# A change to a kernel

A Trainium2 kernel in raw Bass for eight cores. Each change is traced through the code before it is run; then its result is given, and at the end why.

## The inputs

From the reference program:

~~~python
kernel_name = 'mk_conv_seq_d4_conv_nchw384_r4_48164e'
~~~

The reference program's inputs, by name, type and shape, before any split over the cores:

~~~text
x: float32 [16, 96, 16, 16]
L0_conv_norm1_w: float32 [96]
L0_conv_norm2_w: float32 [96]
L0_conv_w_qkv: float32 [96, 288]
L0_conv_b_qkv: float32 [288]
L0_conv_w_proj: float32 [96, 96]
L0_conv_b_proj: float32 [96]
L0_conv_w_mlp1: float32 [96, 384]
L0_conv_b_mlp1: float32 [384]
L0_conv_w_mlp2: float32 [384, 96]
L0_conv_b_mlp2: float32 [96]
L1_conv_weight: float32 [96, 1, 3, 3]
L1_conv_bias: float32 [96]
L2_conv_W1: float32 [8, 96]
L2_conv_W2_1: float32 [8, 12]
L2_conv_W2_2: float32 [8]
L2_conv_W3: float32 [8, 96]
L2_conv_Wfc: float32 [96, 24]
L3_conv_g1: float32 [96]
L3_conv_b1: float32 [96]
L3_conv_Wc: float32 [96, 16, 3, 3]
L3_conv_g2: float32 [96]
L3_conv_b2: float32 [96]
L3_conv_w_fc1: float32 [96, 384]
L3_conv_b_fc1: float32 [384]
L3_conv_w_fc2: float32 [384, 96]
L3_conv_b_fc2: float32 [96]
~~~

## The kernel

This version passes the check below. Parts that the changes do not touch are left out, as marked.

~~~python
from contextlib import ExitStack
import numpy as np
import concourse.bass as bass
from concourse import mybir
F32 = mybir.dt.float32
F32R = mybir.dt.float32r
I32 = mybir.dt.int32
ALU = mybir.AluOpType
ACT = mybir.ActivationFunctionType
AX = mybir.AxisListType
CORES = 8
BATCH, DIM, SIDE = 16, 96, 16
IMGS = BATCH // CORES
PIX = SIDE * SIDE
HEADS, WIN, SHIFT = 8, 8, 4
HD = DIM // HEADS
WTOK = WIN * WIN
WSIDE = SIDE // WIN
NWIN = WSIDE * WSIDE
HPAIRS = HEADS // 2
DVE_KEYS, ACT_KEYS = (4, 1), (1, 3)
HROWS = 32
OUTR = HPAIRS * HROWS
HID = 4 * DIM
MT = HID // 128
GROUPS = 6
GC = DIM // GROUPS
ITERS = 25
EPS = 1e-6
LN_EPS = 1e-5
TINY = 2.0 ** -60
INV_EPS = float(np.float32(1.0) / np.float32(EPS))
RANK = 8
GROWS = 32
PAIRS = GROUPS // 2
PCH = 2 * GC
SLOTS = 4
HALF = SLOTS * GC
BLK = SIDE // 2
OUTER = BLK + 1
PADW = SIDE + 2
BCOL = BLK * BLK
OCOL = OUTER * OUTER
PIXELS = [(r, c) for r in range(2) for c in range(2)]
NEAR = [(dy, dx) for dy in range(2) for dx in range(2)]
FACTOR_GROUPS = ((0, 1), (2, 3), (4, 5))
RATIO_GROUPS = ((0, 2), (1, 3), (4, 5))
FACTOR_PLACE = {g: (c, h) for c, pair in enumerate(FACTOR_GROUPS) for h, g in enumerate(pair)}
RATIO_PLACE = {g: (c, h) for c, pair in enumerate(RATIO_GROUPS) for h, g in enumerate(pair)}
FOUR, TWO = slice(0, 2), slice(2, 3)
PARTS = (FOUR, TWO)
PART_GROUPS = ((0, 1, 2, 3), (4, 5))
SCALE = float(HD) ** -0.5
UNROLL = ((0, SHIFT, SIDE - SHIFT), (SIDE - SHIFT, 0, SHIFT))
FIX = 2.0 ** -16
BOUND = 2.0 ** 15
WMIN = 2.0 ** -14
SQRT2 = float(np.float32(np.sqrt(2.0)))
LN_EXP_SET, SIGMOID_SET, GELU_SET = 6, 2, 10
V_N1, V_N2, V_BQ, V_BK, V_BV, V_BPROJ, V_BM2, V_L1B, V_G2, V_B2, V_BF2, V_W21 = range(12)
V_L1W = 12
V_W1 = V_L1W + 9
V_W3 = V_W1 + GROWS
V_BM1 = V_W3 + GROWS
V_BF1 = V_BM1 + MT
V_G1 = V_BF1 + MT
V_B1 = V_G1 + 1
V_HM = V_B1 + 1
V_PM = V_HM + GROWS
V_GS = V_PM + PAIRS
V_N = V_GS + 1
C_ID = 0
C_SLOT = C_ID + 128
C_RECROW = C_SLOT + 2 * PCH
C_RECCOL = C_RECROW + 128
C_COLMASK = C_RECCOL + 128
C_PLACE = C_COLMASK + PAIRS * GC
C_PLACEONE = C_PLACE + GC + GROUPS * PCH
C_BACK = C_PLACEONE + 3 * GC
C_HEADS = C_BACK + SLOTS * PCH
C_CENTRE = C_HEADS + HROWS
C_N = C_CENTRE + DIM
def shape_constants():
# ... lines 84 to 94 left out
    q = np.arange(2 * PCH)
    c[:, C_SLOT:C_SLOT + 2 * PCH] = slot[:, None] == q[None, :] // GC
    factor_chunk, factor_half = np.array([FACTOR_PLACE[g] for g in k // GC]).T
    ratio_chunk, ratio_half = np.array([RATIO_PLACE[g] for g in k // GC]).T
    c[0:DIM, C_RECROW:C_RECROW + 128] = (factor_half[:, None] == half) & (k[:, None] % GC == chan)
    c[0:DIM, C_RECCOL:C_RECCOL + 128] = ratio_half[:, None] == half
    q = np.arange(PAIRS * GC)
    c[0:DIM, C_COLMASK:C_COLMASK + PAIRS * GC] = (ratio_chunk[:, None] == q // GC) & (k[:, None] % GC == q % GC)
    for g in range(GROUPS):
        c[g * GC:g * GC + GC, C_PLACE + GC + g * PCH:C_PLACE + GC + g * PCH + GC] = np.eye(GC)
    c[0:DIM, C_PLACEONE + GC:C_PLACEONE + 2 * GC] = 1.0
    for s in range(SLOTS):
        c[:, C_BACK + s * PCH:C_BACK + s * PCH + PCH] = (slot[:, None] == s) & (half[:, None] * GC + chan[:, None] == np.arange(PCH))
    row = np.arange(HROWS)
    c[:, C_HEADS:C_HEADS + HROWS] = (p[:, None] // WTOK == row[None, :] // HD) | (row[None, :] >= 2 * HD)
    return v, c
def program(nc, t):
    ctx = ExitStack()
    with ctx:
        def sb(name, shape, dt=F32):
            return ctx.enter_context(nc.sbuf_tensor(name, shape, dt))
        image = [ctx.enter_context(nc.psum_tensor(f"image{j}", [128, PAIRS, 512], F32)) for j in range(IMGS)]
        bank = [image[i // PAIRS][:, i % PAIRS] for i in range(IMGS * PAIRS)]
        bank += [ctx.enter_context(nc.psum_tensor(f"sums{j}", [128, 512], F32))[:, :] for j in range(IMGS)]
# ... lines 119 to 122 left out
        w96 = sb("w96", [DIM, 2 * HID])
        w128 = sb("w128", [128, 2 * MT + 1, DIM])
        wfc = sb("wfc", [3 * GROWS, DIM])
        wm1, wf1 = w96[:, 0:HID], w96[:, HID:2 * HID]
        wm2, wf2, wproj = w128[:, 0:MT], w128[:, MT:2 * MT], w128[:, 2 * MT]
        ident = con[:, C_ID:C_ID + 128]
        slot_ones = con[:, C_SLOT:C_SLOT + 2 * PCH]
        head_ones = con[:, C_HEADS:C_HEADS + HROWS]
# ... lines 131 to 134 left out
        def place(g, c):
            at = C_PLACE + GC + g * PCH - c * GC
            return con[0:DIM, at:at + PCH]
        def place_sum(c):
            at = C_PLACEONE + GC - c * GC
            return con[0:DIM, at:at + PCH]
        def back(s):
            return con[:, C_BACK + s * PCH:C_BACK + s * PCH + PCH]
        def v(col, n=1, rows=DIM):
            return vec[0:rows, col:col + n]
        xw = sb("xw", [DIM, IMGS, PIX])
        x = sb("x", [DIM, IMGS, PIX])
# ... lines 147 to 158 left out
        ao = sb("ao", [OUTR, IMGS, PIX])
        hid = sb("hid", [128, IMGS, MT, PIX])
        x1 = sb("x1", [DIM, IMGS, PIX])
        qi = sb("qi", [DIM, IMGS, PIX], I32)
        qg = sb("qg", [DIM, IMGS, SIDE, SIDE])
# ... lines 164 to 198 left out
        yn = sb("yn", [DIM, IMGS, PIX])
        bf1 = sb("bf1", [128, MT])
        hid2 = sb("hid2", [128, IMGS, MT, PIX])
        out_t = sb("out_t", [DIM, IMGS, PIX])
        names = """ld_xw ld_x ld_vec ld_wqkv ld_wrow ld_con ld_w96 ld_w128 ld_wfc out_done mean_made vb_zero xq_zero tap w_tot
            ld_band
            a_sq a_var a_ln a_rs a_xn w_fold w_inv w_sums w_rec w_abs w_norm m1_fold
            b_qk b_kn b_qn b_v b_q b_kh b_kb b_ka b_kp b_va b_s b_mx b_sub b_exp b_pt b_pta b_ptd b_sums b_ln b_rs b_o b_ao b_pb b_pbs b_pr b_h
            c_sq c_var c_ln c_rs c_xn d_f1 d_g d_f2 d_x1 d_clip d_int d_gt d_qn d_hi d_lo diag_made
            f_c f_y f_pool g_mm g_cmb g_log g_lgs f_s
            h_c h_zc h_sq h_sq_act h_var h_ln h_rs h_g h_xm h_sum h_put h_s1 h_s1r h_nx h_init rec0 r0
            j_back j_z2 j_c j_sq j_var j_ln j_rs j_yn j_zb k_bias k_bf k_fold k_f1 k_g k_f2 k_out""".split()
        names += [f"{n}{j}" for j in range(IMGS) for n in """rec_four rec_two ln_four ln_two y_four y_two tu_four tu_two
            nu_four nu_two cv_four cv_two hp_four hp_two hsum lns hrec hn_four hn_two""".split()]
        S = {n: ctx.enter_context(nc.semaphore(n)) for n in names}
        block = ctx.enter_context(nc.Block())
        def tokens(w):
            return slice(w * WTOK, w * WTOK + WTOK)
        def full(a):
            return a[tuple(slice(None) for _ in a.shape)]
        def made_values(j, e):
            return bank[VAL[j]][64 * e:64 * e + 64, 0:NWIN * DIM // 2].rearrange("p (w g s) -> p w g s", w=NWIN, g=HPAIRS)
        def own_values(j, e):
            return vb[64 * e:64 * e + 64, j].rearrange("p w (g s) -> p w g s", g=HPAIRS)[:, :, :, e * HD:e * HD + HD]
        def pixels(tile, j):
            return tile[:, j].rearrange("p r c -> p (r c)")
        def half_parts(h):
            return slice(h * HALF, h * HALF + HALF)
        def parity(tile, j, row, col):
            return tile[:, j].rearrange("p (i r k c) -> p i r k c", r=2, k=BLK, c=2)[:, :, row, :, col]
        def outer(cols, dy, dx):
            return cols.rearrange("p (i k) -> p i k", i=OUTER)[:, dy:dy + BLK, dx:dx + BLK]
        def square(cols):
            return cols.rearrange("p (i k) -> p i k", i=BLK)
        def recon_of(j, chunks):
            return image[j][:, chunks, 0:OCOL]
        def corr_of(j, chunks):
            return image[j][:, chunks, 0:BCOL]
        QK, VAL, SCORE, PROB, OUT, SUMS, PROJ, WTOT = (0, 1), (2, 3), (4, 5, 6, 7), (0, 1, 2, 3), (4, 6), (5, 7), (0, 1), 6
        VAR_A, VAR_C = (6, 7), (0, 2)
        F1, F2 = ((1, 3, 4), (6, 7, 0)), (5, 6)
        TAPS, GATE, BIAS = (5, 4), 7, 5
        LN1, PUT, PUT_SUM = (3, 4), (5, 6), (7, 3)
        SUM = (6, 7)
        BACK, LN2 = (0, 3), (1, 4)
        K1, K2 = ((2, 0, 6), (5, 3, 7)), (1, 4)
        sums = [bank[SUM[j]][:, 0:BCOL] for j in range(IMGS)]
        def sums_over(j, chunks):
            return sums[j].unsqueeze(1).to_broadcast([128, chunks.stop - chunks.start, BCOL])
        def load_functions(act, which):
            act.add_instruction(mybir.InstLoadActFuncSet(act_func_set_id=which, name=nc.get_next_instruction_name(),
                                                         engine=mybir.EngineType.Activation))
        @block.sync
        def _(sp):
            def load(dst, src):
                sp.dma_start(full(dst), full(t[src])).then_inc(S["ld_" + src], 16)
            load(xw, "xw")
            load(vec, "vec")
            sp.wait_ge(S["ld_xw"], 16)
            sp.wait_ge(S["ld_wqkv"], 16)
            sp.wait_ge(S["ld_vec"], 16)
            load(wrow, "wrow")
            load(con, "con")
            load(band, "band")
            load(w128, "w128")
            load(x, "x")
            load(w96, "w96")
            load(wfc, "wfc")
            for j in range(IMGS):
                sp.wait_ge(S["k_out"], j + 1)
                sp.dma_start(t["out"][:, j], out_t[:, j]).then_inc(S["out_done"], 16)
            sp.wait_ge(S["out_done"], 32)
        @block.gpsimd
        def _(pool):
            nc.gpsimd.memset(vb[:, :, :, :], 0.0).then_inc(S["vb_zero"], 1)
            for tile in (xq_high, xq_low):
# ... lines 275 to 277 left out
            for j in range(IMGS):
                pool.wait_ge(S["b_kn"], j + 1)
                for h in range(DVE_KEYS[j] + ACT_KEYS[j], HEADS):
                    nc.gpsimd.tensor_scalar(kb[:, j, h, :], ks[:, j, :], v(V_BK), v(V_HM + h), ALU.add, ALU.mult).then_inc(S["b_kp"], 1)
            pool.wait_ge(S["ld_con"], 16)
            pool.wait_ge(S["w_inv"], 1)
            nc.gpsimd.tensor_scalar(wcol[:, :], col_mask, wsum[:, 1:2], 0.0, ALU.mult, ALU.add).then_inc(S["w_sums"], 1)
            nc.gpsimd.tensor_scalar(wpair[:, :], v(V_PM, PAIRS), wsum[:, 1:2], 0.0, ALU.mult, ALU.add).then_inc(S["w_sums"], 1)
            pool.wait_ge(S["w_rec"], 1)
            for c in range(PAIRS):
                pool.wait_ge(S["w_abs"], 2 * c + 2)
                w_in = band[:, 1, c].rearrange("p n o -> p (n o)")
                at = PAIRS * GC + c
                nc.gpsimd.tensor_scalar(w_in, w_in, wrec[:, at:at + 1], 0.0, ALU.mult, ALU.add).then_inc(S["w_norm"], 1)
                w_out = band[:, 0, c].rearrange("p n (s o) -> p (n s) o", o=GC)
                nc.gpsimd.tensor_tensor(w_out, w_out, wrec[:, c * GC:c * GC + GC].unsqueeze(1)
                                        .to_broadcast([128, len(NEAR) * SLOTS, GC]), ALU.mult).then_inc(S["w_norm"], 1)
        @block.scalar
        def _(act):
            act.dma_start(full(wqkv), full(t["wqkv"])).then_inc(S["ld_wqkv"], 16)
            load_functions(act, LN_EXP_SET)
            def log_exp(y_out, src, bias, scale, logs, done, n):
                nc.scalar.activation(y_out, src, ACT.Ln, bias=bias).then_inc(S[logs], 1)
                act.wait_ge(S[logs], n)
                nc.scalar.activation(y_out, y_out, ACT.Exp, scale=scale).then_inc(S[done], 1)
# ... lines 303 to 306 left out
            def queries(j):
                act.wait_ge(S["b_qn"], j + 1)
                nc.scalar.activation(qs[:, j, :], qs[:, j, :], ACT.Identity, bias=v(V_BQ)).then_inc(S["b_q"], 1)
            def keys(j):
                act.wait_ge(S["b_kn"], j + 1)
                for h in range(DVE_KEYS[j], DVE_KEYS[j] + ACT_KEYS[j]):
                    nc.scalar.activation(kb[:, j, h, :], ks[:, j, :], ACT.Identity, scale=v(V_HM + h), bias=bk_heads[:, h:h + 1]
                                         ).then_inc(S["b_ka"], 1)
# ... lines 315 to 318 left out
            def exps(k):
                act.wait_ge(S["b_sub"], k + 1)
                nc.scalar.activation(sx[:, k], sx[:, k], ACT.Exp, scale=SCALE).then_inc(S["b_exp"], 1)
            def transposed(k):
                act.wait_ge(S["b_pt"], k + 1)
                nc.scalar.copy(pt[:, k].rearrange("p h n -> p (h n)"), bank[PROB[k]][:, :]).then_inc(S["b_pta"], 1)
            def values(j):
                act.wait_ge(S["b_v"], j + 1)
                for e in range(2):
                    nc.scalar.copy(own_values(j, e), made_values(j, e)).then_inc(S["b_va"], 1)
            def reciprocal_sums(j):
                act.wait_ge(S["b_sums"], j + 1)
                log_exp(rsum[:, j, :], bank[SUMS[j]][0:OUTR, 0:PIX], 0.0, -1.0, "b_ln", "b_rs", j + 1)
# ... lines 332 to 343 left out
            for j in range(IMGS):
                act.wait_ge(S["b_h"], j + 1)
                nc.scalar.square(sq[:, j, :], x[:, j, :]).then_inc(S["c_sq"], 1)
            for j in range(IMGS):
# ... lines 348 to 350 left out
            for j in range(IMGS):
                for m in range(MT):
                    act.wait_ge(S["d_f1"], j * MT + m + 1)
                    nc.scalar.activation(hid[:, j, m, :], bank[F1[j][m]][:, 0:PIX], ACT.Gelu, bias=v(V_BM1 + m, 1, 128)
                                         ).then_inc(S["d_g"], 1)
            load_functions(act, SIGMOID_SET)
            def high(j):
                act.wait_ge(S["d_qn"], (j + 1) * 4)
                act.wait_ge(S["xq_zero"], 2)
                nc.scalar.mul(xq_high[:, j, 1:1 + SIDE, 1:1 + SIDE], qn[:, j], FIX).then_inc(S["d_hi"], 1)
            high(0)
            high(1)
            def convolved(j):
                act.wait_ge(S["f_c"], j + 1)
                nc.scalar.activation(y[:, j], bank[TAPS[j]][0:DIM, 0:PIX], ACT.Identity,
                                     bias=l1b[:, 3:4], accum_out=pooled[:, 0, j:j + 1]).then_inc(S["f_y"], 1)
            def gated(j):
                act.wait_ge(S["g_lgs"], j + 1)
                nc.scalar.activation(zs[:, j], y[:, j], ACT.Sigmoid, bias=lgs[:, j:j + 1]
                                     ).then_inc(S["f_s"], 1)
# ... lines 371 to 380 left out
            def seed(i, j, part):
                chunks, tag = PARTS[part], ("four", "two")[part] + str(j)
                act.wait_ge(S["rec_" + tag], i)
                nc.scalar.activation(ry[:, j, chunks], recon_of(j, chunks), ACT.Ln, bias=TINY).then_inc(S["ln_" + tag], 1)
                act.wait_ge(S["ln_" + tag], i)
                nc.scalar.activation(ry[:, j, chunks], ry[:, j, chunks], ACT.Exp, scale=-1.0).then_inc(S["y_" + tag], 1)
            def inverse_sums(i, j):
                act.wait_ge(S[f"hsum{j}"], i + 1)
                nc.scalar.activation(sums[j], sums[j], ACT.Ln, bias=TINY).then_inc(S[f"lns{j}"], 1)
                act.wait_ge(S[f"lns{j}"], i + 1)
                nc.scalar.activation(sums[j], sums[j], ACT.Exp, scale=-1.0).then_inc(S[f"hrec{j}"], 1)
# ... lines 392 to 400 left out
            def centred_square(h):
                act.wait_ge(S["j_c"], h + 1)
                nc.scalar.square(sq2[:, h, :], bank[LN2[h]][0:DIM, 0:PIX]).then_inc(S["j_sq"], 1)
            def log_variance(h):
                act.wait_ge(S["j_var"], h + 1)
                nc.scalar.activation(sq2[:, h, :], bank[LN2[h]][0:DIM, PIX:2 * PIX], ACT.Ln, bias=LN_EPS).then_inc(S["j_ln"], 1)
            def inverse_deviation(h):
                act.wait_ge(S["j_ln"], h + 1)
                nc.scalar.activation(sq2[:, h, :], sq2[:, h, :], ACT.Exp, scale=-0.5).then_inc(S["j_rs"], 1)
# ... lines 410 to 416 left out
            for h in range(2):
                for m in range(MT):
                    act.wait_ge(S["k_f1"], h * MT + m + 1)
                    nc.scalar.activation(hid2[:, h, m, :], bank[K1[h][m]][:, 0:PIX], ACT.Gelu, bias=bf1[:, m:m + 1]
                                         ).then_inc(S["k_g"], 1)
        @block.vector
        def _(dve):
            link_sem = ctx.enter_context(nc.semaphore("dve_link"))
            count = [0]
            def link(ins):
                count[0] += 1
                ins.then_inc(link_sem, 1)
                dve.wait_ge(link_sem, count[0])
# ... lines 430 to 434 left out
            dve.wait_ge(S["ld_wqkv"], 16)
            nc.vector.tensor_scalar(wqkv[:, :], wqkv[:, :], v(V_N1), None, ALU.mult).then_inc(S["w_fold"], 1)
            dve.wait_ge(S["ld_wrow"], 16)
            link(nc.vector.scalar_tensor_tensor(out=wabs[:, :], in0=wrow[:, :], scalar=-1.0, in1=wrow[:, :], op0=ALU.mult, op1=ALU.max))
            link(nc.vector.tensor_reduce(wsum[:, 0:1], wabs[:, :], AX.X, ALU.add))
            link(nc.vector.tensor_scalar(wsum[:, 0:1], wsum[:, 0:1], EPS, None, ALU.max))
            nc.vector.reciprocal(wsum[:, 1:2], wsum[:, 0:1]).then_inc(S["w_inv"], 1)
            nc.vector.tensor_scalar(bk_heads[:, :], v(V_HM, HEADS), v(V_BK), None, ALU.mult).then_inc(S["b_kh"], 1)
            def scaled(j):
                dve.wait_ge(S["a_rs"], j + 1)
                dve.wait_ge(S["b_qk"], j + 1)
                for tile, at, done in ((ks, PIX, "b_kn"), (qs, 0, "b_qn")):
                    nc.vector.tensor_tensor(tile[:, j, :], bank[QK[j]][0:DIM, at:at + PIX], sq[:, j, :], ALU.mult).then_inc(S[done], 1)
            def keys(j):
                dve.wait_ge(S["b_kn"], j + 1)
                for h in range(DVE_KEYS[j]):
                    ins = nc.vector.tensor_scalar(kb[:, j, h, :], ks[:, j, :], v(V_BK), v(V_HM + h), ALU.add, ALU.mult)
                ins.then_inc(S["b_kb"], 1)
            def for_values(j):
                nc.vector.tensor_tensor(xn[:, j, :], xw[:, j, :], sq[:, j, :], ALU.mult).then_inc(S["a_xn"], 1)
# ... lines 455 to 460 left out
            def maxima(k):
                s3 = bank[SCORE[k]][:, :].rearrange("p (h n) -> p h n", h=HEADS)
                dve.wait_ge(S["b_s"], k + 1)
                nc.vector.tensor_reduce(mx[:, k, :], s3, AX.X, ALU.max).then_inc(S["b_mx"], 1)
                dve.wait_ge(S["b_mx"], k + 1)
                nc.vector.tensor_tensor(sx[:, k], s3, mx[:, k, :].unsqueeze(2).to_broadcast([128, HEADS, WTOK]),
                                        ALU.subtract).then_inc(S["b_sub"], 1)
# ... lines 468 to 471 left out
            def transposed(k):
                dve.wait_ge(S["b_pt"], k + 1)
                nc.vector.tensor_copy(pt[:, k].rearrange("p h n -> p (h n)"), bank[PROB[k]][:, :]).then_inc(S["b_ptd"], 1)
# ... lines 475 to 477 left out
            def absolute_weights(c, m):
                w = band[:, m, c].rearrange("p n o -> p (n o)").bitcast(I32)
                nc.vector.tensor_scalar(w, w, 0x7FFFFFFF, None, ALU.bitwise_and).then_inc(S["w_abs"], 1)
            def after(n):
                dve.wait_ge(S["tap"], n)
            def over_sums(j):
                dve.wait_ge(S["b_o"], j + 1)
                dve.wait_ge(S["b_rs"], j + 1)
                nc.vector.tensor_tensor(ao[:, j, :], bank[OUT[j]][0:OUTR, 0:PIX], rsum[:, j, :], ALU.mult).then_inc(S["b_ao"], 1)
            def attention_residual(j):
                dve.wait_ge(S["b_pr"], j + 1)
                nc.vector.scalar_tensor_tensor(out=x[:, j, :], in0=bank[PROJ[j]][0:DIM, 0:PIX], scalar=pbias[:, :],
                                               in1=x[:, j, :], op0=ALU.add, op1=ALU.add).then_inc(S["b_h"], 1)
            w9, absw, man, pw, up, sg = vec[0:DIM, V_L1W:V_L1W + 9], *(l1w[:, k, :] for k in range(5))
            nc.vector.scalar_tensor_tensor(out=absw, in0=w9, scalar=-1.0, in1=w9, op0=ALU.mult, op1=ALU.max).then_inc(S["tap"], 1)
            nc.vector.tensor_scalar(man, w9, 0.0, None, ALU.is_gt).then_inc(S["tap"], 1)
            nc.vector.tensor_scalar(sg, w9, 0.0, None, ALU.is_lt).then_inc(S["tap"], 1)
            dve.wait_ge(S["ld_band"], 16)
            absolute_weights(0, 1)
            after(3)
            nc.vector.tensor_scalar(absw, absw, WMIN, 1.0, ALU.max, ALU.min).then_inc(S["tap"], 1)
            nc.vector.tensor_tensor(sg, man, sg, ALU.subtract).then_inc(S["tap"], 1)
            absolute_weights(0, 0)
            after(5)
            nc.vector.tensor_scalar(l1i[:, 0, :], absw.bitcast(I32), 0x7FFFFF, 0x3F800000, ALU.bitwise_and, ALU.bitwise_or).then_inc(S["tap"], 1)
            nc.vector.tensor_scalar(l1i[:, 1, :], absw.bitcast(I32), 0x7F800000, None, ALU.bitwise_and).then_inc(S["tap"], 1)
            absolute_weights(1, 1)
            after(7)
            nc.vector.tensor_scalar(up, l1i[:, 0, :].bitcast(F32), SQRT2, 1.0, ALU.is_gt, ALU.add).then_inc(S["tap"], 1)
            dve.wait_ge(S["b_pb"], 1)
            nc.vector.tensor_tensor(pbias[:, :], bank[PROJ[0]][0:DIM, PIX:PIX + 1], v(V_BPROJ), ALU.add).then_inc(S["b_pbs"], 1)
            over_sums(0)
            after(8)
            nc.vector.tensor_tensor(pw, l1i[:, 1, :].bitcast(F32), up, ALU.mult).then_inc(S["tap"], 1)
            absolute_weights(1, 0)
            dve.wait_ge(S["ld_w96"], 16)
            nc.vector.tensor_scalar(wm1, wm1, v(V_N2), None, ALU.mult).then_inc(S["m1_fold"], 1)
            over_sums(1)
            dve.wait_ge(S["ld_x"], 16)
            dve.wait_ge(S["b_pbs"], 1)
            attention_residual(0)
            after(9)
            nc.vector.tensor_tensor(pw, pw, sg, ALU.mult).then_inc(S["tap"], 1)
            dve.wait_ge(S["k_bias"], 1)
            nc.vector.tensor_tensor(bf1[:, :], bank[BIAS][:, 0:MT], v(V_BF1, MT, 128), ALU.add).then_inc(S["k_bf"], 1)
            attention_residual(1)
            absolute_weights(2, 1)
            absolute_weights(2, 0)
            b0, b1, b2, b3 = (l1b[:, k:k + 1] for k in range(4))
            nc.vector.tensor_scalar(b0, v(V_L1B), -BOUND, BOUND - 1, ALU.max, ALU.min).then_inc(S["tap"], 1)
            dve.wait_ge(S["ld_con"], 16)
            for j in range(IMGS):
                dve.wait_ge(S["c_rs"], j + 1)
                nc.vector.tensor_tensor(xn[:, j, :], x[:, j, :], sq[:, j, :], ALU.mult).then_inc(S["c_xn"], 1)
            def diagonal(k):
                return nc.vector.tensor_scalar(diag[:, k, :], con[0:DIM, C_ID:C_ID + DIM], pw[:, k:k + 1], None, ALU.mult)
            after(11)
            nc.vector.tensor_scalar(l1bi[:, :], b0, 1.0 / FIX, None, ALU.mult).then_inc(S["tap"], 1)
            diagonal(0)
            after(12)
            nc.vector.tensor_scalar(b1, l1bi[:, :], FIX, None, ALU.mult).then_inc(S["tap"], 1)
            diagonal(1)
            after(13)
            nc.vector.tensor_tensor(b2, b1, b0, ALU.is_gt).then_inc(S["tap"], 1)
            diagonal(2)
            after(14)
            nc.vector.scalar_tensor_tensor(out=b3, in0=b2, scalar=-FIX, in1=b1, op0=ALU.mult, op1=ALU.add).then_inc(S["tap"], 1)
            for k in range(3, 9):
                ins = diagonal(k)
            ins.then_inc(S["diag_made"], 1)
            nc.vector.tensor_scalar(w2blk[:, :], v(V_HM, GROWS), v(V_W21), None, ALU.mult).then_inc(S["tap"], 1)
            def residual(j):
                dve.wait_ge(S["d_f2"], j + 1)
                nc.vector.scalar_tensor_tensor(out=x1[:, j, :], in0=bank[F2[j]][0:DIM, 0:PIX], scalar=v(V_BM2), in1=x[:, j, :],
                                               op0=ALU.add, op1=ALU.add).then_inc(S["d_x1"], 1)
            def clip(j):
                dve.wait_ge(S["d_x1"], j + 1)
                nc.vector.tensor_scalar(x1[:, j, :], x1[:, j, :], -BOUND, BOUND - 1, ALU.max, ALU.min).then_inc(S["d_clip"], 1)
            def to_int(j):
                dve.wait_ge(S["d_clip"], j + 1)
                nc.vector.tensor_scalar(qi[:, j, :], x1[:, j, :], 1.0 / FIX, None, ALU.mult).then_inc(S["d_int"], 1)
            def rounded_up(j):
                dve.wait_ge(S["d_int"], j + 1)
                nc.vector.scalar_tensor_tensor(out=pixels(qg, j), in0=qi[:, j, :], scalar=FIX, in1=x1[:, j, :], op0=ALU.mult, op1=ALU.is_gt
                                               ).then_inc(S["d_gt"], 1)
            def round_down(j, part):
                (r_from, r_to, rn), (c_from, c_to, cn) = UNROLL[part // 2], UNROLL[part % 2]
                rolled = slice(r_from, r_from + rn), slice(c_from, c_from + cn)
                dve.wait_ge(S["d_gt"], j + 1)
                nc.vector.tensor_tensor(qn[:, j, r_to:r_to + rn, c_to:c_to + cn],
                                        qi[:, j].rearrange("p (r c) -> p r c", r=SIDE)[:, *rolled], qg[:, j, *rolled], ALU.subtract
                                        ).then_inc(S["d_qn"], 1)
            def low(j):
                dve.wait_ge(S["d_hi"], j + 1)
                at = slice(1, 1 + SIDE)
                nc.vector.scalar_tensor_tensor(out=xq_low[:, j, at, at], in0=qn[:, j], scalar=FIX, in1=xq_high[:, j, at, at].bitcast(F32),
                                               op0=ALU.mult, op1=ALU.subtract).then_inc(S["d_lo"], 1)
            for step in (residual, clip, to_int, rounded_up):
                step(0)
            for part in range(4):
                round_down(0, part)
            for step in (residual, clip, to_int):
                step(1)
            low(0)
            rounded_up(1)
            for part in range(4):
                round_down(1, part)
            low(1)
            def first_reciprocal(c):
                dve.wait_ge(S["rec0"], 1)
                nc.vector.reciprocal(r0[:, c], image[0][:, c, 0:OCOL]).then_inc(S["r0"], 1)
            def extremes(j):
                dve.wait_ge(S["f_y"], j + 1)
                for n, op in enumerate((ALU.max, ALU.min)):
                    nc.vector.tensor_reduce(pooled[:, n + 1, j:j + 1], y[:, j], AX.X, op).then_inc(S["f_pool"], 1)
            def combined(j):
                dve.wait_ge(S["g_mm"], j + 1)
                nc.vector.tensor_scalar(cmb[:, j:j + 1], bank[GATE][0:3 * GROWS, j:j + 1], v(V_GS), None, ALU.mult).then_inc(S["g_cmb"], 1)
            def logits(j):
                dve.wait_ge(S["g_log"], j + 1)
                nc.vector.tensor_copy(lgs[:, j:j + 1], bank[GATE][0:DIM, 8 + j:9 + j]).then_inc(S["g_lgs"], 1)
            extremes(0)
            first_reciprocal(0)
            combined(0)
            first_reciprocal(1)
            logits(0)
            nc.vector.tensor_scalar(wf1, wf1, v(V_G2), None, ALU.mult).then_inc(S["k_fold"], 1)
            extremes(1)
            combined(1)
            logits(1)
            first_reciprocal(2)
            dve.wait_ge(S["h_c"], 2)
            nc.vector.tensor_copy(zc[:, :], bank[LN1[1]][0:DIM, 0:PIX]).then_inc(S["h_zc"], 1)
            dve.wait_ge(S["h_zc"], 1)
            nc.vector.tensor_tensor(zq[:, 1], zc[:, :], zc[:, :], ALU.mult).then_inc(S["h_sq"], 1)
            def normalised_input(j):
                dve.wait_ge(S["h_rs"], j + 1)
                nc.vector.scalar_tensor_tensor(out=zx[:, j], in0=zc[:, :] if j else bank[LN1[0]][0:DIM, 0:PIX], scalar=v(V_G1), in1=zr[:, j],
                                               op0=ALU.mult, op1=ALU.mult).then_inc(S["h_g"], 1)
                dve.wait_ge(S["h_g"], j + 1)
                nc.vector.tensor_scalar(zx[:, j], zx[:, j], v(V_B1), EPS, ALU.add, ALU.max).then_inc(S["h_xm"], 1)
            def placed_input(j):
                dve.wait_ge(S["h_sum"], j + 1)
                nc.vector.tensor_scalar(s1[:, j], bank[PUT_SUM[j]][:, 0:OCOL], EPS, None, ALU.max).then_inc(S["h_s1"], 1)
                dve.wait_ge(S["h_s1"], j + 1)
                nc.vector.reciprocal(s1r[:, j], s1[:, j]).then_inc(S["h_s1r"], 1)
                dve.wait_ge(S["h_s1r"], j + 1)
                dve.wait_ge(S["h_put"], j + 1)
                nc.vector.tensor_tensor(nx[:, j], bank[PUT[j]][:, 0:PAIRS * OCOL].rearrange("p (c n) -> p c n", c=PAIRS),
                                        s1r[:, j].unsqueeze(1).to_broadcast([128, PAIRS, OCOL]), ALU.mult).then_inc(S["h_nx"], 1)
            def tagged(j, part):
                return PARTS[part], ("four", "two")[part] + str(j)
            def first_ratio(j, part):
                chunks, tag = tagged(j, part)
                dve.wait_ge(S["h_nx"], j + 1)
                nc.vector.scalar_tensor_tensor(out=nf[:, j, chunks], in0=r0[:, chunks], scalar=INV_EPS, in1=nx[:, j, chunks],
                                               op0=ALU.min, op1=ALU.mult).then_inc(S["nu_" + tag], 1)
            def newton_product(i, j, part):
                chunks, tag = tagged(j, part)
                dve.wait_ge(S["y_" + tag], i)
                nc.vector.scalar_tensor_tensor(out=rt[:, j, chunks], in0=recon_of(j, chunks), scalar=TINY, in1=ry[:, j, chunks],
                                               op0=ALU.add, op1=ALU.mult).then_inc(S["tu_" + tag], 1)
            def seed_ratio(i, j, part):
                chunks, tag = tagged(j, part)
                dve.wait_ge(S["y_" + tag], i)
                nc.vector.scalar_tensor_tensor(out=ru[:, j, chunks], in0=ry[:, j, chunks], scalar=INV_EPS, in1=nx[:, j, chunks],
                                               op0=ALU.min, op1=ALU.mult).then_inc(S["tu_" + tag], 1)
            def ratio(i, j, part):
                chunks, tag = tagged(j, part)
                dve.wait_ge(S["tu_" + tag], 2 * i)
                nc.vector.scalar_tensor_tensor(out=nf[:, j, chunks], in0=rt[:, j, chunks], scalar=2.0, in1=ru[:, j, chunks],
                                               op0=ALU.subtract, op1=ALU.mult).then_inc(S["nu_" + tag], 1)
            def update(i, j, part):
                chunks, tag = tagged(j, part)
                dve.wait_ge(S["cv_" + tag], i + 1)
                nc.vector.scalar_tensor_tensor(out=hf[:, j, chunks], in0=corr_of(j, chunks), scalar=-1.0 if i else 1.0, in1=hf[:, j, chunks],
                                               op0=ALU.mult, op1=ALU.mult).then_inc(S["hp_" + tag], 1)
            def normalise(i, j, part):
                chunks, tag = tagged(j, part)
                dve.wait_ge(S[f"hrec{j}"], i + 1)
                nc.vector.scalar_tensor_tensor(out=hf[:, j, chunks], in0=sums_over(j, chunks), scalar=INV_EPS, in1=hf[:, j, chunks],
                                               op0=ALU.min, op1=ALU.mult).then_inc(S["hn_" + tag], 1)
            for j in range(IMGS):
                normalised_input(j)
# ... lines 662 to 696 left out
            for j in range(IMGS):
                dve.wait_ge(S["j_back"], j + 1)
                nc.vector.tensor_tensor(z2[:, j], bank[BACK[j]][0:DIM, 0:PIX], zs[:, j], ALU.add).then_inc(S["j_z2"], 1)
            for h in range(IMGS):
                dve.wait_ge(S["j_rs"], h + 1)
                nc.vector.tensor_tensor(yn[:, h, :], bank[LN2[h]][0:DIM, 0:PIX], sq2[:, h, :], ALU.mult).then_inc(S["j_yn"], 1)
            for h in range(2):
                dve.wait_ge(S["j_c"], h + 1)
                nc.vector.tensor_scalar(z2[:, h, :], z2[:, h, :], v(V_BF2), None, ALU.add).then_inc(S["j_zb"], 1)
            for h in range(2):
                dve.wait_ge(S["k_f2"], h + 1)
                dve.wait_ge(S["j_zb"], h + 1)
                nc.vector.tensor_tensor(out_t[:, h, :], bank[K2[h]][0:DIM, 0:PIX], z2[:, h, :], ALU.add).then_inc(S["k_out"], 1)
        @block.tensor
        def _(pe):
            def keep_busy(products, b, at=0):
                zeros = nc.const_aps.tensor(0.0, [128, 128], F32)
                for _ in range(products):
                    nc.tensor.matmul(bank[b][0:32, at:at + 128], zeros[:, 0:32], zeros, start=True, stop=True)
            keep_busy(9, 4)
            pe.wait_ge(S["mean_made"], 1)
            def mean_square(j):
                pe.wait_ge(S["a_sq"], j + 1)
                nc.tensor.matmul(bank[VAR_A[j]][0:DIM, 0:PIX], mean_mat, sq[:, j, :], start=True, stop=True).then_inc(S["a_var"], 1)
            def project(j):
                if j == 0:
                    pe.wait_ge(S["w_fold"], 1)
                xf = xw[:, j, :]
                nc.tensor.matmul(bank[QK[j]][0:DIM, PIX:2 * PIX], wqkv[:, DIM:2 * DIM], xf, start=True, stop=True)
                nc.tensor.matmul(bank[QK[j]][0:DIM, 0:PIX], wqkv[:, 0:DIM], xf, start=True, stop=True).then_inc(S["b_qk"], 1)
            def project_values(j):
                pe.wait_ge(S["a_xn"], j + 1)
                wv = wqkv[:, 2 * DIM:3 * DIM].rearrange("p (g e s) -> p g e s", g=HPAIRS, e=2)
                for w in range(NWIN):
                    for e in range(2):
                        at = w * DIM // 2
                        mm = nc.tensor.matmul(bank[VAL[j]][64 * e:64 * e + 64, at:at + DIM // 2], xn[:, j, tokens(w)], wv[:, :, e, :],
                                              start=True, stop=True)
                mm.then_inc(S["b_v"], 1)
            def scores(k):
                j, p = divmod(k, 2)
                pe.wait_ge(S["b_q"], j + 1)
                pe.wait_ge(S["b_kb"], j + 1)
                pe.wait_ge(S["b_ka"], sum(ACT_KEYS[0:j + 1]))
                pe.wait_ge(S["b_kp"], sum(HEADS - a - b for a, b in zip(DVE_KEYS[0:j + 1], ACT_KEYS)))
                for n in range(2):
                    w = 2 * p + n
                    mm = nc.tensor.matmul(bank[SCORE[k]][64 * n:64 * n + 64, :], qs[:, j, tokens(w)], kb[:, j, :, tokens(w)],
                                          start=True, stop=True)
                mm.then_inc(S["b_s"], 1)
            def transpose(k):
                pe.wait_ge(S["b_exp"], k + 1)
                probs = sx[:, k].rearrange("p h n -> p (h n)")
                for hp in range(HPAIRS):
                    mm = nc.tensor.transpose(bank[PROB[k]][:, hp * 128:hp * 128 + 128], probs[:, hp * 128:hp * 128 + 128], ident)
                mm.then_inc(S["b_pt"], 1)
            def attend_sums(k):
# ... lines 754 to 765 left out
            def attend_values(k):
                j, p = divmod(k, 2)
                out = bank[OUT[j]][:, 0:PIX].rearrange("p (u r z c) -> p u z r c", u=WSIDE, r=WIN, z=WSIDE)
                for n in range(2):
                    for hp in range(HPAIRS):
                        rows = slice(hp * HROWS, hp * HROWS + HROWS)
                        mm = nc.tensor.matmul(out[rows, p, n], vb[:, j, 2 * p + n, rows],
                                              pt[:, k, hp, n * WTOK:n * WTOK + WTOK].rearrange("p (r c) -> p r c", r=WIN),
                                              start=True, stop=True)
                if p:
                    mm.then_inc(S["b_o"], 1)
            def project_out(j):
                pe.wait_ge(S["b_ao"], j + 1)
                nc.tensor.matmul(bank[PROJ[j]][0:DIM, 0:PIX], wproj, ao[:, j, :], start=True, stop=True).then_inc(S["b_pr"], 1)
# ... lines 780 to 791 left out
            transpose(1)
            pe.wait_ge(S["b_va"], 2 * IMGS)
            attend_sums(0)
            attend_values(0)
            transpose(2)
            pe.wait_ge(S["w_sums"], 2)
            at = PIX + PAIRS * GC
            nc.tensor.matmul(bank[WTOT][:, PIX:at], rec_col, wcol[:, :], start=True, stop=True)
            nc.tensor.matmul(bank[WTOT][:, at:at + PAIRS], rec_row, wpair[:, :], start=True, stop=True).then_inc(S["w_tot"], 1)
            transpose(3)
            attend_sums(1)
            attend_values(1)
            pe.wait_ge(S["ld_w128"], 16)
            nc.tensor.matmul(bank[PROJ[0]][0:DIM, PIX:PIX + 1], wproj, v(V_BV, 1, OUTR), start=True, stop=True).then_inc(S["b_pb"], 1)
            pe.wait_ge(S["w_rec"], 1)
            attend_sums(2)
            attend_sums(3)
            attend_values(2)
            attend_values(3)
            project_out(0)
            pe.wait_ge(S["ld_w96"], 16)
            for m in range(MT):
                mm = nc.tensor.matmul(bank[BIAS][:, m:m + 1], wf1[:, m * 128:m * 128 + 128], v(V_B2), start=True, stop=True)
            mm.then_inc(S["k_bias"], 1)
            project_out(1)
            for j in range(IMGS):
                pe.wait_ge(S["c_sq"], j + 1)
                nc.tensor.matmul(bank[VAR_C[j]][0:DIM, 0:PIX], mean_mat, sq[:, j, :], start=True, stop=True).then_inc(S["c_var"], 1)
                keep_busy(1, 3)
            pe.wait_ge(S["m1_fold"], 1)
            def expand(j, m):
                nc.tensor.matmul(bank[F1[j][m]][:, 0:PIX], wm1[:, m * 128:m * 128 + 128], xn[:, j, :],
                                 start=True, stop=True).then_inc(S["d_f1"], 1)
            def contract(j, m):
                pe.wait_ge(S["d_g"], j * MT + m + 1)
                return nc.tensor.matmul(bank[F2[j]][0:DIM, 0:PIX], wm2[:, m, :], hid[:, j, m, :], start=(m == 0), stop=(m == MT - 1))
            pe.wait_ge(S["c_xn"], 1)
            for m in range(MT):
                expand(0, m)
            pe.wait_ge(S["c_xn"], 2)
            for m in range(MT - 1):
                expand(1, m)
            pe.wait_ge(S["k_bf"], 1)
            for m in range(MT):
                mm = contract(0, m)
            mm.then_inc(S["d_f2"], 1)
            expand(1, MT - 1)
            for m in range(MT):
                mm = contract(1, m)
            mm.then_inc(S["d_f2"], 1)
            def reconstruction(j, part, taken=None):
                for n, (dy, dx) in enumerate(NEAR):
                    for k, g in enumerate(PART_GROUPS[part]):
                        (c, h), (q, to) = FACTOR_PLACE[g], RATIO_PLACE[g]
                        rows, out = half_parts(h), image[j][half_parts(to), q, 0:OCOL]
                        mm = nc.tensor.matmul(outer(out, dy, dx), band[rows, 1, c, n], square(hf[rows, j, c]), start=(n == 0),
                                              stop=(n == len(NEAR) - 1), skip_group_check=True)
                        if taken and n == 0 and k == 1:
                            mm.then_inc(S[taken], -1)
                return mm
            def reconstruct(j, part):
                tag = ("four", "two")[part] + str(j)
                pe.wait_ge(S["hn_" + tag], 1)
                reconstruction(j, part, "hn_" + tag).then_inc(S["rec_" + tag], 1)
            def correlate(j, part, summed=None):
                tag = ("four", "two")[part] + str(j)
                pe.wait_ge(S["nu_" + tag], 1)
                for n, (dy, dx) in enumerate(NEAR):
                    for k, g in enumerate(PART_GROUPS[part]):
                        (c, to), (q, h) = FACTOR_PLACE[g], RATIO_PLACE[g]
                        rows, out = half_parts(h), image[j][half_parts(to), c, 0:BCOL]
                        mm = nc.tensor.matmul(square(out), band[rows, 0, q, n], outer(nf[rows, j, q], dy, dx), start=(n == 0),
                                              stop=(n == len(NEAR) - 1), skip_group_check=True)
                        if n == 0 and k == 1:
                            mm.then_inc(S["nu_" + tag], -1)
                        if summed and n == 1 and k == 0:
                            mm.then_inc(S[summed], -1)
                mm.then_inc(S["cv_" + tag], 1)
            def factor_sums(j, part, first, last):
                tag = ("four", "two")[part] + str(j)
                pe.wait_ge(S["hp_" + tag], 1)
                chunks = range(PARTS[part].start, PARTS[part].stop)
                for c in chunks:
                    for half in range(2):
                        mm = nc.tensor.matmul(sums[j][half_parts(half)], slot_ones, hf[:, j, c], start=(first and c == chunks[0]),
                                              stop=(last and c == chunks[-1]))
                        if half == 1 and c == chunks[0] and not (last and c == chunks[-1]):
                            mm.then_inc(S["hp_" + tag], -1)
                if last:
                    mm.then_inc(S[f"hsum{j}"], 1)
# ... lines 882 to 885 left out
            def taps(j, n, ks):
                for k in ks:
                    mm = nc.tensor.matmul(bank[TAPS[j]][0:DIM, 0:PIX], diag[:, k, :],
                                          (xq_high, xq_low)[n][:, j, k // 3:k // 3 + SIDE, k % 3:k % 3 + SIDE],
                                          start=(n == 0 and k == 0), stop=(n == 1 and k == 8))
                return mm
            zeros = nc.const_aps.tensor(0.0, [128, 128], F32)
            def cleared(b, n):
                nc.tensor.matmul(bank[b][:, 0:n], zeros, con[:, 0:n], start=True, stop=True)
            def gate(j):
                pe.wait_ge(S["f_y"], j + 1)
                pe.wait_ge(S["f_pool"], 2 * (j + 1))
                for n, w in enumerate((v(V_W1, GROWS), w2blk[:, :], v(V_W3, GROWS))):
                    rows = slice(n * GROWS, n * GROWS + GROWS)
                    mm = nc.tensor.matmul(bank[GATE][rows, j:j + 1], w, pooled[:, n, j:j + 1], start=True, stop=True)
                mm.then_inc(S["g_mm"], 1)
            def gate_logits(j):
                pe.wait_ge(S["g_cmb"], j + 1)
                nc.tensor.matmul(bank[GATE][0:DIM, 8 + j:9 + j], wfc[:, :], cmb[:, j:j + 1], start=True, stop=True).then_inc(S["g_log"], 1)
            def centred(j):
                pe.wait_ge(S["f_s"], j + 1)
                nc.tensor.matmul(bank[LN1[j]][0:DIM, 0:PIX], centre_mat, zs[:, j], start=True, stop=True).then_inc(S["h_c"], 1)
            def variance(j):
                pe.wait_ge(S[("h_sq_act", "h_sq")[j]], 1)
                nc.tensor.matmul(bank[LN1[j]][0:DIM, PIX:2 * PIX], mean_mat, zq[:, j], start=True, stop=True).then_inc(S["h_var"], 1)
            pe.wait_ge(S["diag_made"], 1)
            pe.wait_ge(S["d_hi"], 1)
            taps(0, 0, range(9))
            pe.wait_ge(S["d_lo"], 1)
            taps(0, 1, range(9)).then_inc(S["f_c"], 1)
            pe.wait_ge(S["d_hi"], 2)
            taps(1, 0, range(9))
            pe.wait_ge(S["d_lo"], 2)
            taps(1, 1, range(3))
            gate(0)
            taps(1, 1, range(3, 9)).then_inc(S["f_c"], 1)
            pe.wait_ge(S["ld_wfc"], 16)
            gate_logits(0)
            pe.wait_ge(S["d_x1"], IMGS)
            for j in range(IMGS):
                cleared(PUT[j], PAIRS * OCOL)
            keep_busy(2, PUT[1], PIX)
            centred(0)
            pe.wait_ge(S["g_lgs"], 1)
            gate(1)
            gate_logits(1)
            variance(0)
            keep_busy(1, PUT[1], PIX)
            centred(1)
            pe.wait_ge(S["g_lgs"], IMGS)
            cleared(PUT_SUM[0], OCOL)
            keep_busy(3, PUT[1], PIX)
            variance(1)
            keep_busy(1, PUT[1], PIX)
            pe.wait_ge(S["h_g"], 1)
            cleared(PUT_SUM[1], OCOL)
            def put_sum(j):
                out = bank[PUT_SUM[j]]
                pe.wait_ge(S["h_xm"], j + 1)
                for c in range(2):
                    for quarter in range(4):
                        row, col = 1 - quarter % 2, 1 - c
                        rows = slice(quarter * PCH, quarter * PCH + PCH)
                        mm = nc.tensor.matmul(outer(out[rows, 0:OCOL], row, col), place_sum(c), parity(zx, j, row, col), start=False,
                                              stop=(c == 1), skip_group_check=True)
                mm.then_inc(S["h_sum"], 1)
            def put_input(j):
                out = bank[PUT[j]]
                for q, pair in enumerate(RATIO_GROUPS):
                    for c in range(2):
                        for quarter in range(4):
                            row, col = 1 - quarter % 2, 1 - c
                            rows = slice(quarter * PCH, quarter * PCH + PCH)
                            mm = nc.tensor.matmul(outer(out[rows, q * OCOL:q * OCOL + OCOL], row, col), place(pair[quarter // 2], c),
                                                  parity(zx, j, row, col), start=False, stop=(c == 1), skip_group_check=True)
                mm.then_inc(S["h_put"], 1)
            for j in range(IMGS):
                put_sum(j)
                put_input(j)
            def correlations_and_sums():
                correlate(0, 0)
                correlate(0, 1)
                factor_sums(0, 0, True, False)
                factor_sums(0, 1, False, True)
                correlate(1, 1, summed="hp_two0")
                correlate(1, 0)
            def sums_of_image_1():
                factor_sums(1, 1, True, False)
                factor_sums(1, 0, False, True)
            def next_reconstruction():
                reconstruct(0, 0)
                sums_of_image_1()
                reconstruct(0, 1)
# ... lines 979 to 1005 left out
            for h in range(IMGS):
                pe.wait_ge(S["j_yn"], h + 1)
                for m in range(MT):
                    nc.tensor.matmul(bank[K1[h][m]][:, 0:PIX], wf1[:, m * 128:m * 128 + 128], yn[:, h, :], start=True, stop=True
                                     ).then_inc(S["k_f1"], 1)
            for h in range(2):
                for m in range(MT):
                    pe.wait_ge(S["k_g"], h * MT + m + 1)
                    mm = nc.tensor.matmul(bank[K2[h]][0:DIM, 0:PIX], wf2[:, m, :], hid2[:, h, m, :], start=(m == 0), stop=(m == MT - 1))
                mm.then_inc(S["k_f2"], 1)
def core_arrays(a):
    vec, con = shape_constants()
    def col(c, arr):
        arr = np.asarray(arr)
        arr = arr.reshape(arr.shape[0], -1)
        vec[0:arr.shape[0], c:c + arr.shape[1]] = arr
    def head_rows(arr):
        rows = np.zeros((HPAIRS, HROWS, arr.shape[1]), np.float32)
        rows[:, 0:2 * HD] = arr.reshape(HPAIRS, 2 * HD, arr.shape[1])
        return rows.reshape(OUTR, arr.shape[1])
    bqkv = a["L0_conv_b_qkv"]
    for c, arr in ((V_N1, a["L0_conv_norm1_w"]), (V_N2, a["L0_conv_norm2_w"]), (V_BQ, bqkv[0:DIM]), (V_BK, bqkv[DIM:2 * DIM]),
                   (V_BV, head_rows(bqkv[2 * DIM:, None])), (V_BPROJ, a["L0_conv_b_proj"]), (V_BM2, a["L0_conv_b_mlp2"]),
                   (V_L1B, a["L1_conv_bias"]), (V_G1, a["L3_conv_g1"]), (V_B1, a["L3_conv_b1"]),
                   (V_G2, a["L3_conv_g2"]), (V_B2, a["L3_conv_b2"]), (V_BF2, a["L3_conv_b_fc2"]),
                   (V_W21, a["L2_conv_W2_1"].reshape(DIM)), (V_L1W, a["L1_conv_weight"].reshape(DIM, 9)),
                   (V_W1, a["L2_conv_W1"].T), (V_W3, a["L2_conv_W3"].T),
                   (V_BM1, a["L0_conv_b_mlp1"].reshape(MT, 128).T), (V_BF1, a["L3_conv_b_fc1"].reshape(MT, 128).T)):
        col(c, arr)
    wfc = np.zeros((3, GROWS, DIM), np.float32)
# ... lines 1036 to 1050 left out
    w96 = np.concatenate([a["L0_conv_w_mlp1"], a["L3_conv_w_fc1"]], axis=1)
    w128 = np.concatenate([a[k].reshape(MT, 128, DIM).transpose(1, 0, 2) for k in ("L0_conv_w_mlp2", "L3_conv_w_fc2")]
                          + [head_rows(a["L0_conv_w_proj"])[:, None]], axis=1)
    return {"vec": vec, "con": con, "wqkv": a["L0_conv_w_qkv"], "wrow": a["L3_conv_Wc"].reshape(DIM, GC * 9),
            "band": band.reshape(128, 2, PAIRS, len(NEAR), HALF), "w96": w96, "w128": w128, "wfc": wfc.reshape(3 * GROWS, DIM)}
def kernel(**inputs):
# ... lines 1057 to 1061 left out
    for axis in (2, 3):
        lead = (slice(None),) * axis
        xr = np.concatenate([xr[lead + (slice(SHIFT, None),)], xr[lead + (slice(0, SHIFT),)]], axis=axis)
    maps = []
    for core in range(CORES):
        mine = xr[core * IMGS:(core + 1) * IMGS].transpose(1, 0, 2, 3)
        windows = mine.reshape(DIM, IMGS, WSIDE, WIN, WSIDE, WIN).transpose(0, 1, 2, 4, 3, 5)
        maps.append({**shared, "in_x": np.ascontiguousarray(mine).reshape(DIM, IMGS, PIX),
                     "in_xw": np.ascontiguousarray(windows).reshape(DIM, IMGS, PIX)})
    nc = _bacc.Bacc("TRN2", target_bir_lowering=False, num_devices=CORES)
    t = {k[3:]: nc.dram_tensor(k, val.shape, mybir.dt.from_np(val.dtype), kind="ExternalInput").ap()
         for k, val in maps[0].items()}
    t["out"] = nc.dram_tensor("out_0", (DIM, IMGS, PIX), F32, kind="ExternalOutput").ap()
    program(nc, t)
    r = _run(nc, maps, core_ids=list(range(CORES)))
    each = [r.results[core]["out_0"].reshape(DIM, IMGS, SIDE, SIDE).transpose(1, 0, 2, 3) for core in range(CORES)]
    return np.ascontiguousarray(np.concatenate(each, axis=0))
~~~

## The check

Each version is built for the chip and then run in the instruction-level simulator with its race detector on. The run must end, and the outputs must be finite and agree with the reference within bounds. A version can fail by a data race, a semaphore race, a deadlock, NaN or inf, wrong values, a read of memory that it has not written, or a refusal by the build. The simulator fills memory that was never written with NaN and refuses most reads of bytes that still belong to an earlier tile.

## Change 1, to the kernel above

~~~diff
--- before.py
+++ after.py
@@ -236,7 +236,7 @@
             return image[j][:, chunks, 0:BCOL]
         QK, VAL, SCORE, PROB, OUT, SUMS, PROJ, WTOT = (0, 1), (2, 3), (4, 5, 6, 7), (0, 1, 2, 3), (4, 6), (5, 7), (0, 1), 6
         VAR_A, VAR_C = (6, 7), (0, 2)
-        F1, F2 = ((1, 3, 4), (6, 7, 0)), (5, 6)
+        F1, F2 = ((3, 4, 6), (2, 0, 1)), (5, 7)
         TAPS, GATE, BIAS = (5, 4), 7, 5
         LN1, PUT, PUT_SUM = (3, 4), (5, 6), (7, 3)
         SUM = (6, 7)
@@ -523,6 +523,8 @@
             attention_residual(1)
             absolute_weights(2, 1)
             absolute_weights(2, 0)
+            for j in range(IMGS):
+                nc.vector.tensor_scalar(x1[:, j, :], x[:, j, :], v(V_BM2), None, ALU.add).then_inc(S["d_x1"], 1)
             b0, b1, b2, b3 = (l1b[:, k:k + 1] for k in range(4))
             nc.vector.tensor_scalar(b0, v(V_L1B), -BOUND, BOUND - 1, ALU.max, ALU.min).then_inc(S["tap"], 1)
             dve.wait_ge(S["ld_con"], 16)
@@ -546,13 +548,9 @@
                 ins = diagonal(k)
             ins.then_inc(S["diag_made"], 1)
             nc.vector.tensor_scalar(w2blk[:, :], v(V_HM, GROWS), v(V_W21), None, ALU.mult).then_inc(S["tap"], 1)
-            def residual(j):
+            def clip(j):
                 dve.wait_ge(S["d_f2"], j + 1)
-                nc.vector.scalar_tensor_tensor(out=x1[:, j, :], in0=bank[F2[j]][0:DIM, 0:PIX], scalar=v(V_BM2), in1=x[:, j, :],
-                                               op0=ALU.add, op1=ALU.add).then_inc(S["d_x1"], 1)
-            def clip(j):
-                dve.wait_ge(S["d_x1"], j + 1)
-                nc.vector.tensor_scalar(x1[:, j, :], x1[:, j, :], -BOUND, BOUND - 1, ALU.max, ALU.min).then_inc(S["d_clip"], 1)
+                nc.vector.tensor_scalar(x1[:, j, :], bank[F2[j]][0:DIM, 0:PIX], -BOUND, BOUND - 1, ALU.max, ALU.min).then_inc(S["d_clip"], 1)
             def to_int(j):
                 dve.wait_ge(S["d_clip"], j + 1)
                 nc.vector.tensor_scalar(qi[:, j, :], x1[:, j, :], 1.0 / FIX, None, ALU.mult).then_inc(S["d_int"], 1)
@@ -572,11 +570,11 @@
                 at = slice(1, 1 + SIDE)
                 nc.vector.scalar_tensor_tensor(out=xq_low[:, j, at, at], in0=qn[:, j], scalar=FIX, in1=xq_high[:, j, at, at].bitcast(F32),
                                                op0=ALU.mult, op1=ALU.subtract).then_inc(S["d_lo"], 1)
-            for step in (residual, clip, to_int, rounded_up):
+            for step in (clip, to_int, rounded_up):
                 step(0)
             for part in range(4):
                 round_down(0, part)
-            for step in (residual, clip, to_int):
+            for step in (clip, to_int):
                 step(1)
             low(0)
             rounded_up(1)
@@ -824,14 +822,17 @@
                                  start=True, stop=True).then_inc(S["d_f1"], 1)
             def contract(j, m):
                 pe.wait_ge(S["d_g"], j * MT + m + 1)
-                return nc.tensor.matmul(bank[F2[j]][0:DIM, 0:PIX], wm2[:, m, :], hid[:, j, m, :], start=(m == 0), stop=(m == MT - 1))
+                return nc.tensor.matmul(bank[F2[j]][0:DIM, 0:PIX], wm2[:, m, :], hid[:, j, m, :], start=False, stop=(m == MT - 1))
+            pe.wait_ge(S["k_bf"], 1)
+            for j in range(IMGS):
+                pe.wait_ge(S["d_x1"], j + 1)
+                nc.tensor.matmul(bank[F2[j]][0:DIM, 0:PIX], ident[0:DIM, 0:DIM], x1[:, j, :], start=True, stop=False)
             pe.wait_ge(S["c_xn"], 1)
             for m in range(MT):
                 expand(0, m)
             pe.wait_ge(S["c_xn"], 2)
             for m in range(MT - 1):
                 expand(1, m)
-            pe.wait_ge(S["k_bf"], 1)
             for m in range(MT):
                 mm = contract(0, m)
             mm.then_inc(S["d_f2"], 1)
@@ -921,7 +922,6 @@
             taps(1, 1, range(3, 9)).then_inc(S["f_c"], 1)
             pe.wait_ge(S["ld_wfc"], 16)
             gate_logits(0)
-            pe.wait_ge(S["d_x1"], IMGS)
             for j in range(IMGS):
                 cleared(PUT[j], PAIRS * OCOL)
             keep_busy(2, PUT[1], PIX)
~~~

### Trace

1. The diff, hunk by hunk.
   - Hunk 1: `F1` becomes `((3, 4, 6), (2, 0, 1))` and `F2` becomes `(5, 7)`.
   - Hunk 2: two DVE `tensor_scalar` instructions write `x1[:, j, :] = x[:, j, :] + v(V_BM2)` and raise `d_x1`, right after `absolute_weights(2, 0)`.
   - Hunks 3 and 4: `residual` is gone; `clip` waits on `d_f2` and reads `bank[F2[j]]`.
   - Hunk 5: `contract` uses `start=False`. PE waits `k_bf`, then `d_x1` at j+1, and seeds `bank[F2[j]]` with `ident[0:DIM, 0:DIM]` times `x1`. The later `k_bf` wait is removed.
   - Hunk 6: `pe.wait_ge(S["d_x1"], IMGS)` before `cleared` is removed.

2. F1 banks.
   - Banks 3, 4 and 6 last held PROB[3], OUT[0], and OUT[1] with WTOT. OUT is read by `over_sums`; the PROB copy precedes the last `attend_values`. `expand(0, m)` waits `c_xn` 1, which DVE raises after both `over_sums`. `keep_busy(1, 3)` writes bank 3 from PE only, in program order.
   - Banks 2, 0 and 1 held VAR_C[1], VAR_C[0] with PROJ[0], and PROJ[1]. `c_xn` 2 follows `c_rs` 2, hence both variance reads, and it follows `attention_residual(1)`. These banks are free.

3. F2 banks before the seed.
   - Bank 5 held SUMS[0] and BIAS. The BIAS reader is `bf1`, which raises `k_bf`, and the PE wait on `k_bf` now stands before the seed.
   - Bank 7 held SUMS[1]. Its reader is the Ln that leads to `b_rs` 2, and `over_sums(1)` waits for that before DVE can reach `d_x1` 2.
   - Both banks are free when seeded.

4. Accumulation. The seed has `start=True` over partitions 0 to 95, columns 0 to 255. The PSUM page of the Trainium skill says that `first_mm` clears the bank over the written quadrants, sets the bits of the written elements and overwrites, and that later matmuls without it add.
   - Between seed and contraction, PE writes banks 3, 4, 6, 2, 0 and 1 only, so no clear hits banks 5 or 7.
   - Putting the seed through the PE is the form the page asks for. The contractions for m = 0, 1, 2 give x + b + sum.
   - Shapes: lhsT is 96x96 and rhs 96x256, both F32; `ident` was already used by `transpose`, so `con` is loaded.

5. Deadlock? PE issues the BIAS matmuls (`k_bias`) and `project_out(1)` before the new waits. DVE reaches `x1` with `k_bias` 1 and `b_pr` 2, both already issued by PE. The variance matmuls that feed `c_rs` are also ahead of the new PE waits. Counts: `d_x1` goes 1, 2, and PE waits 1, 2. No cycle.

6. Removed `d_x1` wait before `cleared(PUT[j])`, banks 5 and 6. Bank 5's reader is now `clip(0)`. PE has waited `d_hi` 1 before `taps(0, 0)`; ACT raised that after `d_qn` 4, which follows `d_gt`, `d_int` and `d_clip` of image 0. Bank 7 is read by `clip(1)`, and `gate(0)` writes it after `d_lo` 2, which follows `d_hi` 2 and so `clip(1)`. Bank 6's gelu readers are covered by the `d_g` waits in `contract`. The removal is covered.

7. `clip` rewrites `x1[:, j]`, which the seed matmul reads. `clip` waits `d_f2` j+1, raised by the last contraction, behind the seed in PE's queue; MATMULs complete in program order. This closes. Its operands are legal too: one PSUM input, an SBUF output and immediates.

8. The new `x1` instructions read `x[:, j, :]`. Who writes it? DVE itself, in `attention_residual(j)`, with `.then_inc(S["b_h"], 1)`. Which wait on DVE stands between that write and this read?
   - For j = 1 the stream is `attention_residual(1)`, `absolute_weights(2, 1)`, `absolute_weights(2, 0)`, `x1[:, 0]`, `x1[:, 1]`. None of these has a wait in front of it. `absolute_weights` contains no `wait_ge`, and the loop of hunk 2 has none.
   - For j = 0 the waits after `attention_residual(0)` are `after(9)`, `k_bias` 1 and `b_pr` 2. The ninth `tap` increment is `pw` times `up`, issued before `attention_residual(0)`. `k_bias` comes from PE behind `project_out(0)`. `b_pr` 2 comes from `project_out(1)`, which needs `b_ao` 2, from `over_sums(1)`, also issued before `attention_residual(0)`. None of them follows the write of `x[:, 0]`.

9. Can queue order on DVE stand in for the wait? The VectorE page says that the DRAIN "does not make a same-engine read-after-write safe" and that a semaphore is needed between two consecutive operations. It also reports that one intervening operation removed the stale reads on silicon. So with two or more instructions between, the chip might return the right bytes. The question in the check is whether anything orders the two accesses, and no semaphore does.
   - The surrounding code follows that rule at distance as well: `after(11)` stands before `diagonal(0)`, several instructions behind the `pw` write, and `dve.wait_ge(S["b_pbs"], 1)` stands well behind the `pbias` write.
   - The former reader of `x` on DVE, `residual`, waited `d_f2`, which runs back through `c_xn`, `c_rs` and `c_sq` to ACT's wait on `b_h`. The `xn` product is ordered the same way through `c_rs`. Moving the read ahead of `c_rs` loses that chain.

10. Rest. `to_int` waits `d_clip`; `rounded_up` waits `d_int`, which covers its `x1` read. The seed's `x1` read waits `d_x1`. `V_BM2` lies in `vec`, used by DVE already. Lines 882 to 885 and 979 to 1005 are left out and nothing rests on them. The identity product only reorders the additions in fp32.

11. Forecast: banks, seed, counts and removed waits hold. The fault met first is the read of `x[:, 0]`, then of `x[:, 1]`, by the new DVE instructions after DVE's own in-place writes, with no wait on `b_h` or on anything behind it. It is present on every schedule, since it lies in the program's waits. The race detector should report it as a data race in SBUF. The remaining doubt is whether the detector accepts the distance of intervening instructions as order.

Verdict before the run: it fails with a data race (chance of passing: 14 in 100).

### Result

The version failed with a data race.

~~~text
RaceCondition: Single-core race (core 0)
READ(x) without proper synchronization with prior op WRITE(x) which is DVE instruction #49, but this READ is only synchronized with DVE instructions through #48.
Prior Instruction I-898 : DVE TensorScalarPtr wait:S[b_pr]>=1 out=[dt.float32@x_set:[[512, 96], [1, 256]]] in=[dt.float32@image0_set:[[1536, 96], [1, 256]], dt.float32@pbias_set:[[1, 96], [1, 1]], dt.float32@x_set:[[512, 96], [1, 256]]] op0=AluOpType.add reverse0=False op1=AluOpType.add reverse1=False apply_transpose=False is_tensor_scalar_addr=False is_scalar_tensor_tensor=True is_tensor_tensor_scan=False negate_second_output=False  update:S[b_h]++1
Current Instruction I-907 : DVE TensorScalarPtr out=[dt.float32@x1_set:[[512, 96], [1, 256]]] in=[dt.float32@x_set:[[512, 96], [1, 256]], dt.float32@vec_set+6:[[129, 96], [1, 1]]] op0=AluOpType.add reverse0=False op1=AluOpType.bypass reverse1=False apply_transpose=False is_tensor_scalar_addr=False is_scalar_tensor_tensor=False is_tensor_tensor_scan=False negate_second_output=False  update:S[d_x1]++1
~~~

## Trying a fix

Step 8 found this: I-898, DVE #49 and first to raise `b_h`, is `attention_residual(0)`; I-907 is the new read of `x[:, 0]`, synchronized only through #48. The repair must make both new reads, j = 1 included, wait for `b_h` at j + 1.

~~~diff
--- before.py
+++ after.py
@@ -525,4 +525,5 @@
             absolute_weights(2, 0)
             for j in range(IMGS):
+                dve.wait_ge(S["b_h"], j + 1)
                 nc.vector.tensor_scalar(x1[:, j, :], x[:, j, :], v(V_BM2), None, ALU.add).then_inc(S["d_x1"], 1)
             b0, b1, b2, b3 = (l1b[:, k:k + 1] for k in range(4))
~~~

The waits put each write of `x[:, j]` before the matching read. Both `b_h` increments stand earlier in DVE's own stream, so no cycle can form, and ACT already waits on the same counts 1 and 2. The remaining risk is a second fault hidden by the first, in the reused banks 5 and 7 or where left-out lines touch them; the printed waits cover those hand-overs. Chance of passing: 90 in 100.

The patched version passed the check.

The run confirms that the two waits cure the fault in the simulator; it was not run on a chip. They keep the whole change and only order each new read behind its write. One wait for `b_h` at 2 before the loop would also do. "the printed waits cover those hand-overs" is too strong: no reader of the `VAR_A` products, one of which lies in bank 7, is printed, and for the other reused banks the PROB copy's wait and the WTOT reader stand in left-out lines.

## Why change 1 failed

A same-engine read after write on DVE needs a wait or an explicit drain in the check: the VectorE page of the Trainium skill says that the DRAIN after each DVE op does not make it safe, and the detector reported the unordered pair here. Before the change, `residual` read `x` behind `d_f2`, a chain that reaches back to ACT's wait on `b_h`. The page's measured cases needed one intervening operation; five stand between here for j = 0 and three for j = 1, so likely only the checker objects; not run on a chip.

The trace in hindsight. The forecast was right. Step 8 decided it, by following the waits after `attention_residual(0)` and finding none that covers the write. Two remarks in step 8 are inexact, and nothing turns on them: `attention_residual(1)` does have a wait in front of it, on `b_pr` 2, but that wait precedes the write of `x[:, 1]`; and the ninth `tap` instruction multiplies `l1i[:, 1, :]` by `up` into `pw`, not `pw` by `up`. The closures of steps 2 and 4 rested partly on left-out lines: the PROB copy's wait before `attend_values`, the readers of the variance banks and of WTOT, and the load wait for `con`. Step 11's doubt, whether the detector takes intervening instructions as order, is settled: it does not. The j = 1 pair of steps 8 and 11 is not named by the message; the patched version orders it too, with `b_h` at 2. That the patched version passes also agrees with the bank, seed and removed-wait findings in the simulator.

To carry over. When a read is moved earlier on the engine that wrote the bytes, list every wait and explicit drain between write and read and check that one covers the write; the Trainium skill's VectorE page says the DRAIN after every DVE op does not make a same-engine read after write safe.
